# A change to a kernel

A Trainium2 kernel in Tile for eight cores. Each change is traced through the code before it is run; then its result is given, and at the end why.

## The inputs

From the reference program:

~~~python
kernel_name = 'mk_flamingo_gated_d1_seqx_r4_957b65'
~~~

The reference program's inputs, by name, type and shape, before any split over the cores:

~~~text
x: bfloat16 [4, 512, 512]
ctx_2048: bfloat16 [4, 1601, 512]
g_xattn: bfloat16 [1]
g_ffn: bfloat16 [1]
L0_xattn_q_w: bfloat16 [512, 512]
L0_xattn_q_b: bfloat16 [512]
L0_xattn_k_w: bfloat16 [512, 512]
L0_xattn_k_b: bfloat16 [512]
L0_xattn_v_w: bfloat16 [512, 512]
L0_xattn_v_b: bfloat16 [512]
L0_xattn_k_img_w: bfloat16 [512, 512]
L0_xattn_k_img_b: bfloat16 [512]
L0_xattn_v_img_w: bfloat16 [512, 512]
L0_xattn_v_img_b: bfloat16 [512]
L0_xattn_o_w: bfloat16 [512, 512]
L0_xattn_o_b: bfloat16 [512]
L0_xattn_norm_q_w: bfloat16 [512]
L0_xattn_norm_k_w: bfloat16 [512]
L0_xattn_norm_k_img_w: bfloat16 [512]
L0_ffn_w_gate: bfloat16 [512, 8]
L0_ffn_w_gate_up: bfloat16 [8, 512, 512]
L0_ffn_w_down: bfloat16 [8, 256, 512]
L0_ffn_w_sh_gate_up: bfloat16 [512, 2048]
L0_ffn_w_sh_down: bfloat16 [1024, 512]
~~~

## The kernel

This version passes the check below. Lines that stand in the diff are not repeated here, as marked.

~~~python
import concourse.bass as bass
import concourse.tile as tile
from concourse import mybir
from concourse.libnrt import PhysicalAddress, get_dma_mask_from_physical
from concourse.masks import make_identity
from contextlib import ExitStack
F32 = mybir.dt.float32
BF = mybir.dt.bfloat16
AF = mybir.ActivationFunctionType
OP = mybir.AluOpType
H = 512
NH = 16
HD = 32
IMG = 257
TXTH = 672
QC = 128
NC = 2
E = 8
LIM = 76.0
NBO = 7
def input_shard_spec():
    return {
        "x": (("core_a", "core_b"), "hbm", None),
        "ctx_2048": (("core_a", "core_b"), None, None),
    }
def kernel(tc, ins, outs):
    nc = tc.nc
    out = outs[0]
    with ExitStack() as st:
# ... lines 30 to 53 stand in the diff
        ctx = ins["ctx_2048"][0]
        cn_ = pc.tile([128, 8, H], BF, name="cn", tag="big0")
        cn = cn_[:, 0:NBO, :]
        ident = pc.tile([128, 128], BF, name="ident")
        make_identity(nc, ident[:])
        nc.vector.memset(cn[:, NBO - 1, :], 0.0)
        wnat = {}
        def load_w(name, eng):
            nat = pc.tile([128, 4, 512], BF, name="wnat", tag=f"wgu{7 - len(wnat)}")
            eng.dma_start(out=nat[:], in_=ins[name][:, :].rearrange("(o p) c -> p o c", p=128))
            wnat[name] = nat
        names = ["L0_xattn_norm_k_w", "L0_xattn_k_b", "L0_xattn_norm_q_w", "L0_xattn_norm_k_img_w",
                 "L0_xattn_k_img_b", "L0_xattn_v_b", "L0_xattn_v_img_b"]
        NKW, KB, NQW, NKIW, KIB, VB, VIB = range(7)
        vrow = pc.tile([8, H], BF, name="vrow")
        gt = pc.tile([128, 2], BF, name="gt")
        qb_bc = pc.tile([128, H], BF, name="qb_bc")
        ob_bc = pc.tile([128, H], BF, name="ob_bc")
        xs = pc.tile([128, NC, H], BF, name="xs")
        for i, n in enumerate(names):
            nc.scalar.dma_start(out=vrow[i:i + 1, :], in_=ins[n][:].unsqueeze(0))
        nc.scalar.dma_start(out=qb_bc[:], in_=ins["L0_xattn_q_b"][:].partition_broadcast(128))
        nc.scalar.dma_start(out=xs[:], in_=ins["x"][0].rearrange("(t p) c -> p t c", p=128))
        load_w("L0_xattn_k_w", nc.sync)
        nc.sync.dma_start(out=cn[:, 1:6, :], in_=ctx[bass.ds(par * TXTH + IMG, 640), :].rearrange("(b p) c -> p b c", p=128))
        nc.sync.dma_start(out=cn[0:32, 6, :], in_=ctx[bass.ds(par * TXTH + IMG + 640, 32), :])
        load_w("L0_xattn_q_w", nc.sync)
        nc.sync.dma_start(out=cn[64:65, 6, :], in_=ctx[256:257, :])
        nc.sync.dma_start(out=cn[:, 0, :], in_=ctx[bass.ds(par * 128, 128), :])
        load_w("L0_xattn_v_w", nc.sync)
        load_w("L0_xattn_k_img_w", nc.sync)
        load_w("L0_xattn_v_img_w", nc.sync)
        load_w("L0_xattn_o_w", nc.sync)
        nc.gpsimd.dma_start(out=gt[:, 0:1], in_=ins["g_xattn"][:].partition_broadcast(128))
        nc.gpsimd.dma_start(out=gt[:, 1:2], in_=ins["g_ffn"][:].partition_broadcast(128))
# ... lines 89 to 97 stand in the diff
            for j in range(4):
                nc.gpsimd.memset(hs[j * 32:(j + 1) * 32, oc, oc * 4 + j:oc * 4 + j + 1], 1.0)
        V = pc.tile([128, NBO + 1, NH, 33], BF, name="V")
        nc.gpsimd.memset(V[:, 0:6, :, 32:33], 1.0)
        nc.gpsimd.memset(V[:, 6:8, :, :], 0.0)
        nc.gpsimd.memset(V[0:64, 6, :, 32:33], 1.0)
        nc.gpsimd.memset(V[64:65, 7, :, 32:33], 1.0)
        iota = pc.tile([128, E], F32, name="iota")
        nc.gpsimd.iota(iota[:], [[1, E]], base=0, channel_multiplier=0, allow_small_or_imprecise_dtypes=True)
        kk = pc.tile([128, 8, NH], F32, name="kk")
        nc.vector.memset(kk[:, 6:8, :], 0.0)
        sq_ = pc.tile([128, 4, 896], BF, name="sq", tag="big2")
        sq = sq_[:, :, 0:840]
        nc.vector.memset(sq[:, :, 800:840], 0.0)
        ssk = pc.tile([128, 8], F32, name="ssk")
        nc.vector.memset(ssk[:], 1.0)
        nlk = pc.tile([128, 1], F32, name="nlk")
        nc.vector.memset(nlk[:], 0.0)
        nlq = pc.tile([128, 1], F32, name="nlq")
        nc.vector.memset(nlq[:], 0.0)
        tg = pc.tile([128, NC], F32, name="tg")
        nc.scalar.activation(tg[:], gt[:], AF.Tanh)
        cnt = [0]
        def evict(out_, in_):
            cnt[0] += 1
            if cnt[0] % 2 == 0:
                nc.vector.tensor_copy(out_, in_)
            else:
                nc.scalar.copy(out_, in_)
# ... lines 127 to 140 stand in the diff
        def layernorm(dst, src):
            stats = small.tile([128, 6], F32, name="stats", tag="stats")
            nc.vector.bn_stats(stats[:], src)
            mv = small.tile([128, 2], F32, name="mv", tag="mv")
            nc.vector.bn_aggr(mv[:], stats[:])
            ve = small.tile([128, 1], F32, name="ve", tag="ve")
            nc.vector.tensor_scalar_add(ve[:], mv[:, 1:2], 1e-5)
            rs = small.tile([128, 1], F32, name="rs", tag="rs")
            rsqrt(rs[:], ve[:])
# ... lines 150 to 159 stand in the diff
        qsm = pc.tile([128, 4], F32, name="qsm")
        vbs = pc.tile([128, 4], F32, name="vbs")
        cT = pc.tile([128, 4, 1024], BF, name="cT", tag="big1")
        qss = pc.tile([128, NC, NH], F32, name="qss")
        def ctx_t(b):
            rows = 65 if b == 6 else 128
            t = tp_tile()
            for cc in range(4):
                nc.tensor.transpose(t[:, cc * 128:cc * 128 + rows], cn[0:rows, b, cc * 128:(cc + 1) * 128], ident[0:rows, 0:rows])
            evict(cT[:, :, b * 128:b * 128 + rows], t[:, 0:512].rearrange("p (c k) -> p c k", c=4)[:, :, 0:rows])
        def vectors():
            t = tp_tile()
            for oc in range(4):
# ... lines 173 to 189 stand in the diff
                for cc in range(4):
                    nc.tensor.matmul(kp[:, oc:oc + 1], w[:, cc, oc * 128:(oc + 1) * 128], cT[:, cc, 832:833],
# ... lines 192 to 199 stand in the diff
            for i, b in enumerate(blks):
                c0, rows = {6: (768, 32), 7: (768, 65)}.get(b, (b * 128, 128))
                for oc in range(4):
                    nc.tensor.matmul(ssp[0:rows, i * 16:(i + 1) * 16], sq[:, oc, c0:c0 + rows], hs[:, oc, :],
                                     start=first, stop=i == len(blks) - 1 and oc == 3, skip_group_check=True)
                    first = False
            parts, c0 = [], blks[0]
            n = len(blks) - 1
            parts.append((slice(0, 128), slice(c0, c0 + n), ssp[:, 0:n * 16].rearrange("p (b h) -> p b h", h=NH)))
            lr = slice(0, 32) if blks[-1] == 6 else slice(64, 65)
# ... lines 210 to 220 stand in the diff
            if i == 0:
                nc.vector.reduce_max(nrm[:, 0, :], kk[:].rearrange("p b h -> p h b"), axis=mybir.AxisListType.X)
            t = tp_tile()
            nc.tensor.transpose(t[0:NH, 0:128], nrm[:, i, :], ident[:])
            nc.vector.reduce_max(dst[0:NH, :], t[0:NH, 0:128], axis=mybir.AxisListType.X)
        def x_t(c):
            xn = small.tile([128, H], BF, name="xn", tag="xn")
            layernorm(xn[:], xs[:, c, :])
            t = tp_tile()
            for cc in range(4):
                nc.tensor.transpose(t[:, cc * 128:(cc + 1) * 128], xn[:, cc * 128:(cc + 1) * 128], ident[:])
            xnT = small.tile([128, 4, QC], BF, name="xnT", tag="aT")
            evict(xnT[:], t[:, 0:512].rearrange("p (c k) -> p c k", c=4))
            return xnT
# ... lines 235 to 243 stand in the diff
            nc.vector.tensor_scalar_add(ss[:], ss[:], 512e-6)
            rq = small.tile([128, 1], F32, name="rq", tag="rq")
            rsqrt(rq[:], ss[:])
            qn = small.tile([128, H], BF, name="qn", tag="attn")
            nc.vector.tensor_scalar_mul(qn[:], qf[:], rq[:])
            return qn
        def q_t(c, qn):
# ... lines 251 to 265 stand in the diff
            for oc in range(4):
                nc.tensor.matmul(qs_ps[:, 0:NH], sqq[:, oc, :], hs[:, oc, :], start=oc == 0, stop=oc == 3)
            nc.vector.tensor_copy(qss[:, c, :], qs_ps[:, 0:NH])
        def vproj(b, w):
            vp = pp_tile()
            n = 32 if b == 6 else 128
            for cc in range(4):
                nc.tensor.matmul(vp[0:n, :], cT[:, cc, b * 128:b * 128 + n], w[:, cc, :], start=cc == 0, stop=cc == 3)
            evict(V[0:n, b, :, 0:32], vp[0:n, :].rearrange("p (h d) -> p h d", h=NH))
        def vlone(w):
            vp = pp_tile()
# ... lines 277 to 291 stand in the diff
                self.acc, self.fresh, self.queue = {}, {}, []
            def unit(self, kind, g):
                bank, slot = self.banks(kind, g)
                if bank not in self.acc:
# ... lines 296 to 318 stand in the diff
        att0 = Attention(0, lambda kind, g: divmod(kind * 4 + g, 3), 3)
        with tc.manual_schedule(engines={mybir.EngineType.PE}):
            wkT = transpose_w("L0_xattn_k_w")
# ... lines 322 to 361 stand in the diff
                lambda: qsums(0, qT[0]),
                lambda: qsums(1, qT[1]),
# ... lines 364 to 383 stand in the diff
                pa_ = PhysicalAddress.from_phys(me ^ 1)
# ... lines 385 to 399 stand in the diff
        wg = pc.tile([128, 4, E], BF, name="wg")
        nc.sync.dma_start(out=wg[:], in_=ins["L0_ffn_w_gate"][:, :].rearrange("(c p) e -> p c e", p=128))
        nc.sync.dma_start(out=wsg[:], in_=ins["L0_ffn_w_sh_gate_up"][:, :].rearrange("(c p) f -> p c f", p=128))
        nc.sync.dma_start(out=wsd[:], in_=ins["L0_ffn_w_sh_down"][:, :].rearrange("(c p) f -> p c f", p=128))
        wgu = []
        for e in range(E):
            w = pc.tile([128, 4, 512], BF, name=f"wgu{e}", tag=f"wgu{e}")
            nc.sync.dma_start(out=w[:], in_=ins["L0_ffn_w_gate_up"][e].rearrange("(c p) f -> p c f", p=128))
            nc.sync.dma_start(out=wdn[:, e], in_=ins["L0_ffn_w_down"][e].rearrange("(c p) f -> p c f", p=128))
            wgu.append(w)
        def head_t(attn, aT, g):
            t = tb()
            nc.tensor.transpose(t[:, 0:128], attn[:, g * 128:(g + 1) * 128], ident[:])
# ... lines 413 to 424 stand in the diff
                nc.vector.reciprocal(rc[:, 0:n], att0.acc[i][:, 0:n, :, 32:33])
                nc.vector.tensor_tensor(tmp[:, i * 3:i * 3 + n], att0.acc[i][:, 0:n, :, 0:32], rc[:, 0:n].broadcast_to([128, n, 4, HD]), OP.mult)
            attn = small.tile([128, H], BF, name="attn", tag="attn")
            nc.vector.tensor_add(attn[:].rearrange("p (g h d) -> p g h d", g=4, h=4), tmp[:, 0:4], tmp[:, 4:8])
            aT = small.tile([128, 4, QC], BF, name="aT", tag="aT")
            for g in range(4):
                head_t(attn, aT, g)
            return aT
        def attention1():
            attn = small.tile([128, H], BF, name="attn", tag="attn")
# ... lines 435 to 442 stand in the diff
                head_t(attn, aT, g)
            return aT
        def attention_safe(c):
            aT = small.tile([128, 4, QC], BF, name="aT", tag="aT")
            attn = small.tile([128, H], BF, name="attn", tag="attn")
# ... lines 448 to 459 stand in the diff
                    t = tb()
                    for j in range(4):
                        nc.tensor.transpose(t[:, j * 128:(j + 1) * 128], mr[:, j * 128:(j + 1) * 128], ident[:])
                    mq = small.tile([128, 4], F32, name="mq", tag="ls")
                    nc.vector.reduce_max(mq[:], t[:, 0:512].rearrange("p (j k) -> p j k", j=4), axis=mybir.AxisListType.X)
                    mb = small.tile([128, 4], BF, name="mb", tag="comb")
                    nc.vector.tensor_copy(mb[:], mq[:])
                    bc = sp()
                    for j in range(4):
                        nc.tensor.matmul(bc[:, j * 128:(j + 1) * 128], mb[:, j:j + 1].broadcast_to([128, 128]), ident[:], start=True, stop=True)
# ... lines 470 to 487 stand in the diff
                head_t(attn, aT, g)
            return aT
# ... lines 490 to 496 stand in the diff
            o = sp()
            for cc in range(4):
                nc.tensor.matmul(o[:], aT[:, cc, :], woT[:, cc, :], start=cc == 0, stop=cc == 3)
            xb = small.tile([128, H], F32, name="xb", tag="xb")
            nc.vector.scalar_tensor_tensor(xb[:], ob_bc[:], tg[:, 0:1], xs[:, c], OP.mult, OP.add)
            x1 = small.tile([128, H], F32, name="x1", tag="x1")
            nc.vector.scalar_tensor_tensor(x1[:], o[:], tg[:, 0:1], xb[:], OP.mult, OP.add)
            hn = small.tile([128, H], BF, name="hn", tag="xn")
            layernorm(hn[:], x1[:])
            t = tb()
            for cc in range(4):
                nc.tensor.transpose(t[:, cc * 128:(cc + 1) * 128], hn[:, cc * 128:(cc + 1) * 128], ident[:])
            hT = small.tile([128, 4, QC], BF, name="hT", tag="hT")
            nc.vector.tensor_copy(hT[:], t[:, 0:512].rearrange("p (c k) -> p c k", c=4))
            lg = sp()
            for cc in range(4):
                nc.tensor.matmul(lg[:, 0:E], hT[:, cc, :], wg[:, cc, :], start=cc == 0, stop=cc == 3)
            ls = small.tile([128, E], F32, name="ls", tag="ls")
            nc.vector.tensor_copy(ls[:], lg[:, 0:E])
            mx = small.tile([128, E], F32, name="mx", tag="mx")
            mi = small.tile([128, E], mybir.dt.uint32, name="mi", tag="mi")
            nc.vector.max_with_indices(mx[:], mi[:], ls[:])
            mf = small.tile([128, 2], F32, name="mf", tag="mf")
            nc.vector.tensor_copy(mf[:], mi[:, 0:2])
            d = small.tile([128, 1], F32, name="d", tag="d")
            nc.vector.tensor_sub(d[:], mx[:, 0:1], mx[:, 1:2])
            w12 = small.tile([128, 2], F32, name="w12", tag="w12")
            nc.scalar.activation(w12[:, 0:1], d[:], AF.Tanh, scale=0.5)
            nc.vector.tensor_scalar(w12[:, 1:2], w12[:, 0:1], -0.25, 0.25, OP.mult, OP.add)
            nc.vector.tensor_scalar(w12[:, 0:1], w12[:, 0:1], 0.25, 0.25, OP.mult, OP.add)
            cb = small.tile([128, 2, E], F32, name="cb", tag="cb")
            for i in range(2):
                nc.vector.tensor_scalar(cb[:, i], iota[:], mf[:, i:i + 1], w12[:, i:i + 1], OP.is_equal, OP.mult)
            comb = small.tile([128, E], BF, name="comb", tag="comb")
            nc.vector.tensor_add(comb[:], cb[:, 0], cb[:, 1])
            wb = small.tile([128, E, QC], BF, name="wb", tag="wb")
            for half in range(2):
                wp = sp()
                for e in range(4):
                    nc.tensor.matmul(wp[:, e * 128:(e + 1) * 128], comb[:, half * 4 + e:half * 4 + e + 1].broadcast_to([128, 128]), ident[:],
                                     start=True, stop=True)
                nc.vector.tensor_copy(wb[:, half * 4:half * 4 + 4, :], wp[:].rearrange("p (e k) -> p e k", e=4))
            return x1, hT, wb
        units = [("s", i) for i in range(4)] + [("e", e) for e in range(E)]
# ... lines 541 to 547 stand in the diff
                            lhsT = wgu[i][:, cc, fc * 128:(fc + 1) * 128]
                        else:
                            f0 = (fc // 2) * 1024 + (i * 2 + fc % 2) * 128
                            lhsT = wsg[:, cc, f0:f0 + 128]
                        nc.tensor.matmul(gu[:, fc * QC:(fc + 1) * QC], lhsT, hT[:, cc, :], start=cc == 0, stop=cc == 3, skip_group_check=True)
                th = fpool.tile([128, 2 * QC], F32, name="th", tag="th")
                nc.scalar.activation(th[:], gu[:, 0:2 * QC], AF.Tanh, scale=0.5)
                sg = fpool.tile([128, 2 * QC], F32, name="sg", tag="sg")
                nc.vector.scalar_tensor_tensor(sg[:], th[:], 1.0, gu[:, 0:2 * QC], OP.add, OP.mult)
                act = fpool.tile([128, 2, QC], BF, name="act", tag="act")
                if kd == "e":
                    a0 = fpool.tile([128, 2, QC], BF, name="a0", tag="a0")
                    nc.vector.tensor_mul(a0[:].rearrange("p f q -> p (f q)"), gu[:, 2 * QC:], sg[:])
                    nc.vector.tensor_tensor(act[:], a0[:], wb[:, i:i + 1, :].broadcast_to([128, 2, QC]), OP.mult)
                else:
                    nc.vector.scalar_tensor_tensor(act[:].rearrange("p f q -> p (f q)"), sg[:], 0.5, gu[:, 2 * QC:], OP.mult, OP.mult)
                for fc in range(2):
                    wd = wdn[:, i, fc, :] if kd == "e" else wsd[:, i * 2 + fc, :]
                    nc.tensor.matmul(facc[:], act[:, fc, :], wd, start=ui == 0 and fc == 0, stop=ui == len(units) - 1 and fc == 1)
                yield
            mine = small.tile([128, H], BF, name="mine", tag="mine")
            nc.vector.scalar_tensor_tensor(mine[:], facc[:], tg[:, 1:2], x1[:], OP.mult, OP.add)
            return mine
        ov = out[:, :, :].rearrange("b s h -> (b s) h").rearrange("(r t p) h -> p r t h", r=8, p=128)
        def gather(c, mine, extra=False):
            every = pc.tile([128, 8, H], BF, name=f"every{c}", tag=f"big{c}")
            with tc.collective(replica_groups=groups, shared_outs=[every[:]] + ([nallq[:]] if extra else []), sems=2 if extra else 1) as cc_:
                if extra:
                    cc_.remote_dma_broadcast_einops(nallq[:], nlq[:], remote_sem=cc_.sems[1], repeat="R p f -> S p R f")
                cc_.remote_dma_broadcast_einops(every[:], mine[:], remote_sem=cc_.sems[0], repeat="R p f -> S p R f")
                if extra:
                    cc_.wait_inc(cc_.sems[1], 16, acquire=[nallq[:]])
                cc_.wait_inc(cc_.sems[0], 16, acquire=[every[:]])
            nc.sync.dma_start(out=ov[:, :, c], in_=every[:])
        def run(gen):
            try:
                while True:
                    next(gen)
            except StopIteration as stop:
                return stop.value
        a0 = attention0_rest()
        second = attention1()
        ch0 = chain(0, a0)
        first = ffn(0, *ch0)
        step = 0
        while True:
            try:
                next(second)
            except StopIteration as stop:
# ... lines 597 to 603 stand in the diff
        bnd = pc.tile([128, 2], F32, name="bnd")
        nc.vector.reduce_max(bnd[:, 0:1], nallk[:, :, 0], axis=mybir.AxisListType.X)
        nc.vector.reduce_max(bnd[:, 1:2], nallq[:, :, 0], axis=mybir.AxisListType.X)
        bprod = pc.tile([128, 1], BF, name="bprod")
        nc.vector.tensor_mul(bprod[:], bnd[:, 0:1], bnd[:, 1:2])
        t = tb()
        nc.tensor.transpose(t[0:1, 0:128], bprod[:], ident[:])
        bmax = pc.tile([1, 1], F32, name="bmax")
        nc.vector.reduce_max(bmax[:], t[0:1, 0:128], axis=mybir.AxisListType.X)
        flag = pc.tile([1, 1], mybir.dt.int32, name="flag")
        nc.vector.tensor_scalar(flag[:], bmax[:], LIM * LIM, None, OP.is_gt)
        m1 = run(ffn(1, *ch1))
        gather(1, m1)
        unsafe = nc.values_load(flag[0:1, 0:1], min_val=0, max_val=1)
        with tc.If(unsafe != 0):
            for c in range(NC):
                a = attention_safe(c)
                gather(c, run(ffn(c, *chain(c, a))))
~~~

## The check

Each version is built for the chip and then run in the instruction-level simulator with its race detector on. The run must end, and the outputs must be finite and agree with the reference within bounds. A version can fail by a data race, a semaphore race, a deadlock, NaN or inf, wrong values, a read of memory that it has not written, or a refusal by the build. The simulator fills memory that was never written with NaN and refuses most reads of bytes that still belong to an earlier tile. Tile gives a tile its slot at its first write; tiles of one tag take their slots in the order in which the code first writes them, while other ready work may be reordered; a deadlock over slots is found when the kernel is built.

## Change 1, to the kernel above

~~~diff
--- before.py
+++ after.py
@@ -30,24 +30,33 @@
         pc = st.enter_context(tc.tile_pool(name="const", bufs=1))
         wtp = st.enter_context(tc.tile_pool(name="wtp", bufs=3))
         small = st.enter_context(tc.tile_pool(name="small", bufs=2))
-        ppool = st.enter_context(tc.tile_pool(name="pp", bufs=6))
+        ppool = st.enter_context(tc.tile_pool(name="pp", bufs=4))
         fpool = st.enter_context(tc.tile_pool(name="ff", bufs=2))
-        ps = st.enter_context(tc.tile_pool(name="ps", bufs=4, space=bass.MemoryType.PSUM))
+        ps = st.enter_context(tc.tile_pool(name="ps", bufs=2, space=bass.MemoryType.PSUM))
         pa = st.enter_context(tc.tile_pool(name="pa", bufs=1, space=bass.MemoryType.PSUM))
+        half = []
+        def s_half():
+            if not half:
+                t = ps.tile([128, 2, 512], F32, name="s", tag="s")
+                half.extend([t[:, 1], t[:, 0]])
+            return half.pop()
+        cctr = [0]
         def sp():
-            return ps.tile([128, 512], F32, name="s", tag="s")
+            cctr[0] += 1
+            return pa.tile([128, 512], F32, name="gu", tag=f"acc{1 + cctr[0] % 2}")
         def tb():
-            return ps.tile([128, 1024], BF, name="tb", tag="s")
+            cctr[0] += 1
+            return pa.tile([128, 1024], BF, name="tb", tag=f"acc{1 + cctr[0] % 2}")
         tctr = [0]
-        slots = [(ps, "s"), (pa, "acc0"), (ps, "s"), (pa, "acc1"), (ps, "s"), (pa, "acc2"), (ps, "s"), (pa, "facc")]
+        slots = ["s", "acc0", "s", "acc1", "s", "acc2", "s", "facc"]
+        def pp_tile():
+            tag = slots[tctr[0] % len(slots)]
+            tctr[0] += 1
+            if tag == "s":
+                return s_half()
+            return pa.tile([128, 512], F32, name="pp", tag=tag)[:]
         def tp_tile():
-            pool, tag = slots[tctr[0] % len(slots)]
-            tctr[0] += 1
-            return pool.tile([128, 1024], BF, name="tb", tag=tag)
-        def pp_tile():
-            pool, tag = slots[tctr[0] % len(slots)]
-            tctr[0] += 1
-            return pool.tile([128, 512], F32, name="pp", tag=tag)
+            return pp_tile().bitcast(BF)
         pid = nc.sync.partition_id()
         par = pid % 2
         groups = [list(range(8))]
@@ -89,9 +98,10 @@
         nc.gpsimd.dma_start(out=ob_bc[:], in_=ins["L0_xattn_o_b"][:].partition_broadcast(128))
         negh = pc.tile([128, 16], F32, name="negh")
         nc.vector.memset(negh[:], -0.5)
-        qbd = [pc.tile([128, 4, 4 * QC], BF, name=f"qbd{c}") for c in range(NC)]
-        for c in range(NC):
-            nc.gpsimd.memset(qbd[c][:], 0.0)
+        qbt = [pc.tile([128, 4, 4 * QC], BF, name=f"qbt{c}") for c in range(NC)]
+        qbi = [pc.tile([128, 4, 4 * QC], BF, name=f"qbi{c}") for c in range(NC)]
+        for t_ in qbt + qbi:
+            nc.gpsimd.memset(t_[:], 0.0)
         hs = pc.tile([128, 4, NH], BF, name="hs")
         nc.gpsimd.memset(hs[:], 0.0)
         for oc in range(4):
@@ -127,14 +137,14 @@
         def transpose_w(name):
             nat = wnat[name]
             wT = wtp.tile([128, 4, H], BF, name="wT", tag="wT")
-            for half in range(2):
+            for hf in range(2):
                 t = tp_tile()
-                tv = t[:].rearrange("p (c o k) -> p c o k", c=2, o=4)
+                tv = t.rearrange("p (c o k) -> p c o k", c=2, o=4)
                 for cc in range(2):
                     for oc in range(4):
-                        c0 = (half * 2 + cc) * 128
+                        c0 = (hf * 2 + cc) * 128
                         nc.tensor.transpose(tv[:, cc, oc], nat[:, oc, c0:c0 + 128], ident[:])
-                evict(wT[:, half * 2:half * 2 + 2, :], t[:].rearrange("p (c o) -> p c o", c=2))
+                evict(wT[:, hf * 2:hf * 2 + 2, :], t.rearrange("p (c o) -> p c o", c=2))
             return wT
         def rsqrt(out_, in_, p0=0):
             nc.gpsimd.tensor_tensor(out_, in_, negh[p0:p0 + in_.shape[0], 0:in_.shape[-1]], op=OP.pow)
@@ -150,10 +160,15 @@
             nc.vector.tensor_scalar(dst, src, mv[:, 0:1], rs[:], OP.subtract, OP.mult)
         kT = pc.tile([128, 4, 800], BF, name="kT")
         nc.vector.memset(kk[:, 0:6, :], 0.0)
-        kM = pc.tile([128, 4, 66], BF, name="kM")
-        rk = pc.tile([128, 8], F32, name="rk")
-        rkp = pc.tile([128, 8], F32, name="rkp")
+        kMt = pc.tile([128, 4, 66], BF, name="kMt")
+        kMi = pc.tile([128, 4, 66], BF, name="kMi")
+        nc.gpsimd.memset(kMt[:], 0.0)
+        nc.gpsimd.memset(kMi[:], 0.0)
+        ones = pc.tile([128, 128], BF, name="ones")
+        nc.gpsimd.memset(ones[:], 1.0)
         rk2 = pc.tile([128, 8], F32, name="rk2")
+        qst = pc.tile([128, 4], F32, name="qst")
+        qsi = pc.tile([128, 4], F32, name="qsi")
         nrm = pc.tile([128, 2, NH], BF, name="nrm")
         vcol = pc.tile([128, 4, 8], F32, name="vcol")
         qsc = pc.tile([128, 4], F32, name="qsc")
@@ -173,17 +188,29 @@
                 nc.tensor.transpose(t[:, oc * 8:oc * 8 + 7], vrow[0:7, oc * 128:(oc + 1) * 128], ident[0:7, 0:7])
             nc.vector.tensor_copy(vcol[:, :, 0:7], t[:, 0:32].rearrange("p (o v) -> p o v", v=8)[:, :, 0:7])
             nc.vector.tensor_scalar_mul(qsc[:], vcol[:, :, NQW], float(512.0 / (32.0 ** 0.5)))
+            nc.vector.tensor_mul(qst[:], qsc[:], vcol[:, :, NKW])
+            nc.vector.tensor_mul(qsi[:], qsc[:], vcol[:, :, NKIW])
             nc.vector.tensor_max(qsm[:], vcol[:, :, NKW], vcol[:, :, NKIW])
             nc.vector.scalar_tensor_tensor(qsm[:], vcol[:, :, NKW], -1.0, qsm[:], OP.mult, OP.max)
             nc.vector.scalar_tensor_tensor(qsm[:], vcol[:, :, NKIW], -1.0, qsm[:], OP.mult, OP.max)
+            nc.vector.tensor_mul(qsm[:], qsm[:], qsc[:])
             nc.vector.tensor_add(vbs[:], vcol[:, :, VB], vcol[:, :, VIB])
-        def kproj(w, bi, wi, oc, c0, n):
-            kp = pp_tile()
-            for cc in range(4):
-                nc.tensor.matmul(kp[:, 0:n], w[:, cc, oc * 128:(oc + 1) * 128], cT[:, cc, c0:c0 + n], start=cc == 0, stop=cc == 3)
-            bias = vcol[:, oc, bi:bi + 1]
-            nc.scalar.activation(sq[:, oc, c0:c0 + n], kp[:, 0:n], AF.Square, bias=bias)
-            nc.vector.tensor_scalar(kT[:, oc, c0:c0 + n], kp[:, 0:n], bias, vcol[:, oc, wi:wi + 1], OP.add, OP.mult)
+        def key_scale(c0, n):
+            ss = pp_tile()
+            for oc in range(4):
+                nc.tensor.matmul(ss[:, 0:n], ones[:], sq[:, oc, c0:c0 + n], start=oc == 0, stop=oc == 3)
+            se = small.tile([128, 336], F32, name="se", tag="se")
+            nc.vector.tensor_scalar_add(se[:, 0:n], ss[:, 0:n], 512e-6)
+            rkb = small.tile([128, 336], F32, name="rkb", tag="rkb")
+            nc.gpsimd.tensor_tensor(rkb[:, 0:n], se[:, 0:n], negh[:, 0:1].broadcast_to([128, n]), op=OP.pow)
+            return rkb
+        def kproj(w, bi, oc, c0, n, kp):
+            for cc in range(4):
+                nc.tensor.matmul(kp, w[:, cc, oc * 128:(oc + 1) * 128], cT[:, cc, c0:c0 + n], start=cc == 0, stop=cc == 3, skip_group_check=True)
+            nc.scalar.activation(sq[:, oc, c0:c0 + n], kp, AF.Square, bias=vcol[:, oc, bi:bi + 1])
+        def kstore(bi, kps, rkb, c0, n):
+            for oc in range(4):
+                nc.vector.scalar_tensor_tensor(kT[:, oc, c0:c0 + n], kps[oc], vcol[:, oc, bi:bi + 1], rkb[:, 0:n], OP.add, OP.mult)
         def klone(w):
             kp = pp_tile()
             for oc in range(4):
@@ -192,8 +219,11 @@
                                      start=cc == 0, stop=cc == 3, skip_group_check=True)
             kb = small.tile([128, 4], F32, name="kb", tag="mq")
             nc.vector.tensor_add(kb[:], kp[:, 0:4], vcol[:, :, KIB])
-            nc.vector.tensor_mul(kM[:, :, 64], kb[:], vcol[:, :, NKIW])
             nc.vector.tensor_mul(sq[:, :, 832], kb[:], kb[:])
+            return kb
+        def klone_store(kb):
+            rkb = key_scale(832, 1)
+            nc.vector.tensor_scalar_mul(kMi[:, :, 64], kb[:], rkb[:, 0:1])
         def ksums(blks):
             ssp = pp_tile()
             first = True
@@ -210,11 +240,8 @@
             parts.append((lr, slice(blks[-1], blks[-1] + 1), ssp[lr, n * 16:(n + 1) * 16].rearrange("p (b h) -> p b h", h=NH)))
             for r, cs, src in parts:
                 nc.vector.reduce_sum(ssk[r, cs], src, axis=mybir.AxisListType.X)
-            for r, cs, src in parts:
                 nc.vector.tensor_scalar_add(ssk[r, cs], ssk[r, cs], 512e-6)
-                rsqrt(rk[r, cs], ssk[r, cs], r.start)
-            for r, cs, src in parts:
-                nc.vector.tensor_mul(rk2[r, cs], rk[r, cs], rk[r, cs])
+                nc.vector.reciprocal(rk2[r, cs], ssk[r, cs])
                 w = cs.stop - cs.start
                 nc.vector.tensor_tensor(kk[r, cs, :], src, rk2[r, cs].unsqueeze(2).broadcast_to([r.stop - r.start, w, NH]), OP.mult)
         def norm_max(i, dst):
@@ -235,9 +262,9 @@
         def qproj(c, xnT, wqT):
             q_ps = pp_tile()
             for cc in range(4):
-                nc.tensor.matmul(q_ps[:], xnT[:, cc, :], wqT[:, cc, :], start=cc == 0, stop=cc == 3)
+                nc.tensor.matmul(q_ps, xnT[:, cc, :], wqT[:, cc, :], start=cc == 0, stop=cc == 3)
             qf = small.tile([128, H], F32, name="qf", tag="xb")
-            nc.vector.tensor_add(qf[:], q_ps[:], qb_bc[:])
+            nc.vector.tensor_add(qf[:], q_ps, qb_bc[:])
             ss = small.tile([128, 1], F32, name="ss", tag="ss")
             junk = small.tile([128, H], BF, name="junk", tag="xn")
             nc.scalar.activation(junk[:], qf[:], AF.Square, accum_out=ss[:])
@@ -251,15 +278,17 @@
             t = tp_tile()
             for oc in range(4):
                 nc.tensor.transpose(t[:, oc * 128:(oc + 1) * 128], qn[:, oc * 128:(oc + 1) * 128], ident[:])
-            qT = small.tile([128, 4, QC], BF, name="qT", tag="hT")
-            nc.vector.tensor_tensor(qT[:], t[:, 0:512].rearrange("p (o k) -> p o k", o=4), qsc[:].unsqueeze(2).broadcast_to([128, 4, QC]), OP.mult)
-            for j in range(4):
-                sl = slice(j * 32, (j + 1) * 32)
-                nc.vector.tensor_copy(qbd[c][sl, :, j * QC:(j + 1) * QC], qT[sl])
-            return qT
-        def qsums(c, qT):
-            qw = small.tile([128, 4, QC], F32, name="qw", tag="x1")
-            nc.vector.tensor_tensor(qw[:], qT[:], qsm[:].unsqueeze(2).broadcast_to([128, 4, QC]), OP.mult)
+            tv = t[:, 0:512].rearrange("p (o k) -> p o k", o=4)
+            for qb, w, eng in ((qbt, qst, nc.vector), (qbi, qsi, nc.gpsimd)):
+                qT = small.tile([128, 4, QC], BF, name="qT", tag="hT")
+                nc.vector.tensor_tensor(qT[:], tv, w[:].unsqueeze(2).broadcast_to([128, 4, QC]), OP.mult)
+                for j in range(4):
+                    sl = slice(j * 32, (j + 1) * 32)
+                    eng.tensor_copy(qb[c][sl, :, j * QC:(j + 1) * QC], qT[sl])
+            qw = small.tile([128, 4, QC], BF, name="qw", tag="qw")
+            nc.vector.tensor_tensor(qw[:], tv, qsm[:].unsqueeze(2).broadcast_to([128, 4, QC]), OP.mult)
+            return qw
+        def qsums(c, qw):
             sqq = small.tile([128, 4, QC], BF, name="sqq", tag="wb")
             nc.scalar.activation(sqq[:], qw[:], AF.Square)
             qs_ps = pp_tile()
@@ -277,15 +306,16 @@
             for cc in range(4):
                 nc.tensor.matmul(vp[0:65, :], cT[:, cc, 768:833], w[:, cc, :], start=cc == 0, stop=cc == 3)
             nc.scalar.copy(V[64:65, 7, :, 0:32], vp[64:65, :].rearrange("p (h d) -> p h d", h=NH))
-        for t_ in (rk, rkp):
-            nc.vector.memset(t_[:], 1.0)
         kTp = pc.tile([128, 4, 800], BF, name="kTp")
         Vp = pc.tile([128, NBO, NH, 33], BF, name="Vp")
-        rkm = pc.tile([128, 1], F32, name="rkm")
-        own = {b: (kT, [(V, b, int(b == 0))], rk[:, b:b + 1], 128, b) for b in range(6)}
-        partner = {b: (kTp, [(Vp, b, int(b == 0))], rkp[:, b:b + 1], 128, b) for b in range(6)}
-        mixed = (kM, [(V, 6, 0), (V, 7, 1)], rkm[0:65, :], 65, 0)
+        own = {b: ([(kT, qbt if b else qbi)], [(V, b, int(b == 0))], 128, b) for b in range(6)}
+        partner = {b: ([(kTp, qbt if b else qbi)], [(Vp, b, int(b == 0))], 128, b) for b in range(6)}
+        mixed = ([(kMt, qbt), (kMi, qbi)], [(V, 6, 0), (V, 7, 1)], 65, 0)
         blocks = list(own.values()) + list(partner.values()) + [mixed]
+        def scores(dst, blk, g, c):
+            ks, vl, rows, b = blk
+            for i, (kt, qb) in enumerate(ks):
+                nc.tensor.matmul(dst, kt[:, g, b * 128:b * 128 + rows], qb[c][:, g, :], start=i == 0, stop=i == len(ks) - 1)
         class Attention:
             def __init__(self, c, banks, lag):
                 self.c, self.banks, self.lag = c, banks, lag
@@ -296,23 +326,29 @@
                     self.acc[bank] = pa.tile([128, 3, 4, 33], F32, name="acc", tag=f"acc{bank % 3}")
                     self.fresh[bank] = True
                 return bank, self.acc[bank][:, slot]
-            def step(self, blk, g, last=False):
-                kt, vl, sc, rows, b = blk
-                sc_ps = sp()
-                nc.tensor.matmul(sc_ps[0:rows, :], kt[:, g, b * 128:b * 128 + rows], qbd[self.c][:, g, :], start=True, stop=True)
-                P = ppool.tile([128, 4 * QC], BF, name="P", tag="P")
-                nc.scalar.activation(P[0:rows, :], sc_ps[0:rows, :], AF.Exp, scale=sc)
-                self.queue.append((P, vl, rows, g, last))
+            def step(self, todo, last=False):
+                rows = todo[0][0][2]
+                if len(todo) == 2:
+                    sc_ps = ps.tile([128, 2, 512], F32, name="s", tag="s")
+                else:
+                    sc_ps = s_half().unsqueeze(1)
+                n = len(todo)
+                for i, (blk, g) in enumerate(todo):
+                    scores(sc_ps[0:rows, i], blk, g, self.c)
+                P = ppool.tile([128, 2, 4 * QC], BF, name="P", tag="P")
+                nc.scalar.activation(P[0:rows, 0:n], sc_ps[0:rows, 0:n], AF.Exp)
+                self.queue.append((P, todo, last))
                 if len(self.queue) > self.lag:
                     self.pv()
             def pv(self):
-                P, vl, rows, g, last = self.queue.pop(0)
-                for vt, vb, kind in vl:
-                    bank, acc = self.unit(kind, g)
-                    for j in range(4):
-                        nc.tensor.matmul(acc[:, j, :], P[0:rows, j * QC:(j + 1) * QC], vt[0:rows, vb, g * 4 + j, :],
-                                         start=self.fresh[bank], stop=last, skip_group_check=True)
-                        self.fresh[bank] = False
+                P, todo, last = self.queue.pop(0)
+                for i, ((ks, vl, rows, b), g) in enumerate(todo):
+                    for vt, vb, kind in vl:
+                        bank, acc = self.unit(kind, g)
+                        for j in range(4):
+                            nc.tensor.matmul(acc[:, j, :], P[0:rows, i, j * QC:(j + 1) * QC], vt[0:rows, vb, g * 4 + j, :],
+                                             start=self.fresh[bank], stop=last, skip_group_check=True)
+                            self.fresh[bank] = False
             def flush(self):
                 while self.queue:
                     self.pv()
@@ -322,40 +358,62 @@
             for b in [1, 2, 3, 4, 5, 6]:
                 ctx_t(b)
             vectors()
-            for c0 in (128, 464):
-                for oc in range(4):
-                    kproj(wkT, KB, NKW, oc, c0, 336)
+            kA = [pp_tile()[:, 0:336] for _ in range(4)]
+            for oc in range(4):
+                kproj(wkT, KB, oc, 128, 336, kA[oc])
+            kB = []
+            for oc in range(2):
+                kB.append(pp_tile()[:, 0:336])
+                kproj(wkT, KB, oc, 464, 336, kB[oc])
+            rkb = key_scale(128, 336)
+            kstore(KB, kA, rkb, 128, 336)
+            for oc in range(2, 4):
+                kB.append(pp_tile()[:, 0:336])
+                kproj(wkT, KB, oc, 464, 336, kB[oc])
             wqT = transpose_w("L0_xattn_q_w")
+            rkb = key_scale(464, 336)
+            kstore(KB, kB, rkb, 464, 336)
             xnT = [x_t(0), None]
             qn = [qproj(0, xnT[0], wqT), None]
-            ksums([1, 2, 3, 4, 5, 6])
+            wvT = transpose_w("L0_xattn_v_w")
             xnT[1] = x_t(1)
-            wvT = transpose_w("L0_xattn_v_w")
             ctx_t(0)
+            qT = [None, None]
+            vproj(1, wvT)
+            qT[0] = q_t(0, qn[0])
             qn[1] = qproj(1, xnT[1], wqT)
-            qT = [None, None]
-            qT[0] = q_t(0, qn[0])
-            vproj(1, wvT)
-            slots[:] = [(pa, "facc"), (ps, "s")]
+            vproj(2, wvT)
+            slots[:] = ["facc", "s"]
             hold = {}
             def late_t(key, name):
                 hold[key] = transpose_w(name)
             def late_q(c):
                 qT[c] = q_t(c, qn[c])
+            def late_ki():
+                kp = pp_tile()
+                hold["kp"] = [kp[:, oc * 128:(oc + 1) * 128] for oc in range(4)]
+                for oc in range(4):
+                    kproj(hold["ki"], KIB, oc, 0, 128, hold["kp"][oc])
+            def late_ks():
+                rkb = key_scale(0, 128)
+                kstore(KIB, hold["kp"], rkb, 0, 128)
+            def late_kl():
+                hold["kb"] = klone(hold["ki"])
             fill = [
+                lambda: vproj(3, wvT),
                 lambda: late_t("ki", "L0_xattn_k_img_w"),
-                lambda: vproj(2, wvT),
-                lambda: [kproj(hold["ki"], KIB, NKIW, oc, 0, 128) for oc in (0, 1)],
-                lambda: [kproj(hold["ki"], KIB, NKIW, oc, 0, 128) for oc in (2, 3)],
-                lambda: klone(hold["ki"]),
-                lambda: vproj(3, wvT),
-                lambda: ksums([0, 7]),
                 lambda: vproj(4, wvT),
+                late_ki,
                 lambda: late_t("vi", "L0_xattn_v_img_w"),
+                late_ks,
                 lambda: vproj(5, wvT),
+                late_kl,
                 lambda: vproj(6, wvT),
+                lambda: klone_store(hold["kb"]),
                 lambda: vproj(0, hold["vi"]),
                 lambda: vlone(hold["vi"]),
+                lambda: ksums([1, 2, 3, 4, 5, 6]),
+                lambda: ksums([0, 7]),
                 lambda: norm_max(0, nlk),
                 lambda: late_q(1),
                 lambda: late_t("o", "L0_xattn_o_w"),
@@ -364,20 +422,19 @@
             ]
             for b in (1, 2, 3, 4, 5, 0):
                 for g in range(4):
-                    att0.step(own[b], g)
+                    att0.step([(own[b], g)])
                     if fill:
                         fill.pop(0)()
             nc.vector.tensor_max(nrm[:, 1, :], qss[:, 0, :], qss[:, 1, :])
             norm_max(1, nlq)
             woT = hold["o"]
-        nc.vector.tensor_copy(kM[:, :, 0:32], kT[:, :, 768:800])
+        nc.vector.tensor_copy(kMt[:, :, 0:32], kT[:, :, 768:800])
         nallk = pc.tile([128, 8, 1], F32, name="nallk")
         nallq = pc.tile([128, 8, 1], F32, name="nallq")
-        with tc.collective(replica_groups=groups, shared_outs=[kTp[:], Vp[:], rkp[:], nallk[:]], sems=4) as cc_:
+        with tc.collective(replica_groups=groups, shared_outs=[kTp[:], Vp[:], nallk[:]], sems=3) as cc_:
             pairs = [
                 (0, kTp[:].rearrange("p b k -> p (b k)"), kT[:].rearrange("p b k -> p (b k)")),
-                (1, rkp[:], rk[:]),
-                (2, Vp[:].rearrange("p b h d -> p (b h d)"), V[:, 0:NBO].rearrange("p b h d -> p (b h d)")),
+                (1, Vp[:].rearrange("p b h d -> p (b h d)"), V[:, 0:NBO].rearrange("p b h d -> p (b h d)")),
             ]
             for arm in tc.SwitchCoreId([mybir.EngineType.Pool], n=128):
                 me = int(arm) % 128
@@ -385,15 +442,12 @@
                 mask = get_dma_mask_from_physical(me, me ^ 1)
                 for i, dst, src in pairs:
                     cc_.remote_dma(dst, src, remote_sem=cc_.sems[i], pid=pa_.pnc, routing_id=pa_.rid, dma_engine_mask=mask)
-            cc_.remote_dma_broadcast_einops(nallk[:], nlk[:], remote_sem=cc_.sems[3], repeat="R p f -> S p R f")
-            cc_.wait_inc(cc_.sems[3], 16, acquire=[nallk[:]])
-            for (i, dst, src), tl in zip(pairs, (kTp, rkp, Vp)):
+            cc_.remote_dma_broadcast_einops(nallk[:], nlk[:], remote_sem=cc_.sems[2], repeat="R p f -> S p R f")
+            cc_.wait_inc(cc_.sems[2], 16, acquire=[nallk[:]])
+            for (i, dst, src), tl in zip(pairs, (kTp, Vp)):
                 cc_.wait_inc(cc_.sems[i], 16, acquire=[tl[:]])
-        nc.vector.tensor_copy(kM[:, :, 32:64], kTp[:, :, 768:800])
+        nc.vector.tensor_copy(kMt[:, :, 32:64], kTp[:, :, 768:800])
         nc.vector.tensor_copy(V[32:64, 6, :, :], Vp[0:32, 6, :, :])
-        nc.vector.tensor_copy(rkm[0:32, :], rk[0:32, 6:7])
-        nc.vector.tensor_copy(rkm[32:64, :], rkp[0:32, 6:7])
-        nc.vector.tensor_copy(rkm[64:65, :], rk[64:65, 7:8])
         wdn = pc.tile([128, E, 2, 512], BF, name="wdn")
         wsg = pc.tile([128, 4, 2048], BF, name="wsg")
         wsd = pc.tile([128, 8, 512], BF, name="wsd")
@@ -413,12 +467,12 @@
             nc.vector.tensor_scalar_add(aT[:, g, :], t[:, 0:128], vbs[:, g:g + 1])
         def attention0_rest():
             for b in (1, 2, 3, 4, 5, 0):
-                for g in range(4):
-                    att0.step(partner[b], g)
-            for g in range(4):
-                att0.step(mixed, g, last=True)
+                for g in (0, 2):
+                    att0.step([(partner[b], g), (partner[b], g + 1)])
+            for g in (0, 2):
+                att0.step([(mixed, g), (mixed, g + 1)], last=True)
             att0.flush()
-            tmp = pc.tile([128, 9, 4, HD], F32, name="tmp9", tag="tmp9")
+            tmp = pc.tile([128, 9, 4, HD], F32, name="tmp9", tag="big2")
             for i in range(3):
                 n = 3 if i < 2 else 2
                 rc = small.tile([128, 3, 4, 1], F32, name="rc", tag="rc")
@@ -435,8 +489,8 @@
             aT = small.tile([128, 4, QC], BF, name="aT", tag="aT")
             att = Attention(1, lambda kind, g: (3 * g, kind), 2)
             for g in range(4):
-                for i, blk in enumerate(blocks):
-                    att.step(blk, g, last=i == len(blocks) - 1)
+                for i in range(0, len(blocks), 2):
+                    att.step([(blk, g) for blk in blocks[i:i + 2]], last=i == len(blocks) - 1)
                     yield
                 att.flush()
                 normalise(attn, att.acc[3 * g], g)
@@ -448,12 +502,13 @@
             for g in range(4):
                 m = pc.tile([128, 2, 512], F32, name="m", tag="big2")
                 nc.vector.memset(m[:], -3.0e38)
-                for bi, (kt, vl, sc, rows, b) in enumerate(blocks):
-                    s = sp()
-                    nc.tensor.matmul(s[0:rows, :], kt[:, g, b * 128:b * 128 + rows], qbd[c][:, g, :], start=True, stop=True)
+                for blk in blocks:
+                    vl, rows = blk[1], blk[2]
+                    s = s_half()
+                    scores(s[0:rows, :], blk, g, c)
                     parts = [(slice(0, 64), 0), (slice(64, 65), 1)] if len(vl) == 2 else [(slice(0, 128), vl[0][2])]
                     for sl, kind in parts:
-                        nc.vector.scalar_tensor_tensor(m[sl, kind, :], s[sl, :], sc[sl], m[sl, kind, :], OP.mult, OP.max)
+                        nc.vector.tensor_tensor(m[sl, kind, :], s[sl, :], m[sl, kind, :], OP.max)
                 for kind in range(2):
                     mr = ppool.tile([128, 512], BF, name="mr", tag="P")
                     nc.vector.tensor_copy(mr[:], m[:, kind, :])
@@ -470,18 +525,19 @@
                     nc.vector.tensor_copy(m[:, kind, :], bc[:])
                 acc = pa.tile([128, 3, 4, 33], F32, name="acc", tag="acc0")
                 first = True
-                for bi, (kt, vl, sc, rows, b) in enumerate(blocks):
-                    s = sp()
-                    nc.tensor.matmul(s[0:rows, :], kt[:, g, b * 128:b * 128 + rows], qbd[c][:, g, :], start=True, stop=True)
-                    P = ppool.tile([128, 4 * QC], BF, name="P", tag="P")
+                for bi, blk in enumerate(blocks):
+                    vl, rows = blk[1], blk[2]
+                    s = s_half()
+                    scores(s[0:rows, :], blk, g, c)
+                    P = ppool.tile([128, 2, 4 * QC], BF, name="P", tag="P")
                     sh = small.tile([128, 512], F32, name="sh", tag="xb")
                     parts = [(slice(0, 64), 0), (slice(64, 65), 1)] if len(vl) == 2 else [(slice(0, 128), vl[0][2])]
                     for sl, kind in parts:
-                        nc.vector.scalar_tensor_tensor(sh[sl, :], s[sl, :], sc[sl], m[sl, kind, :], OP.mult, OP.subtract)
-                    nc.scalar.activation(P[0:rows, :], sh[0:rows, :], AF.Exp)
+                        nc.vector.tensor_tensor(sh[sl, :], s[sl, :], m[sl, kind, :], OP.subtract)
+                    nc.scalar.activation(P[0:rows, 0], sh[0:rows, :], AF.Exp)
                     for j in range(4):
                         for vt, vb, kind in vl:
-                            nc.tensor.matmul(acc[:, kind, j, :], P[0:rows, j * QC:(j + 1) * QC], vt[0:rows, vb, g * 4 + j, :],
+                            nc.tensor.matmul(acc[:, kind, j, :], P[0:rows, 0, j * QC:(j + 1) * QC], vt[0:rows, vb, g * 4 + j, :],
                                              start=first, stop=bi == len(blocks) - 1, skip_group_check=True)
                             first = False
                 normalise(attn, acc, g)
@@ -490,7 +546,7 @@
         def normalise(attn, acc, g):
             rc = small.tile([128, 3, 4, 1], F32, name="rc", tag="rc")
             nc.vector.reciprocal(rc[:, 0:2], acc[:, 0:2, :, 32:33])
-            tmp = pc.tile([128, 2, 4, HD], F32, name="tmp", tag="tmp9")
+            tmp = pc.tile([128, 2, 4, HD], F32, name="tmp", tag="big2")
             nc.vector.tensor_tensor(tmp[:], acc[:, 0:2, :, 0:32], rc[:, 0:2].broadcast_to([128, 2, 4, HD]), OP.mult)
             nc.vector.tensor_add(attn[:, g * 128:(g + 1) * 128].rearrange("p (h d) -> p h d", h=4), tmp[:, 0], tmp[:, 1])
         def chain(c, aT):
@@ -541,7 +597,7 @@
         def ffn(c, x1, hT, wb):
             facc = pa.tile([128, 512], F32, name="facc", tag="facc")
             for ui, (kd, i) in enumerate(units):
-                gu = pa.tile([128, 512], F32, name="gu", tag=f"acc{1 + ui % 2}")
+                gu = sp()
                 for fc in range(4):
                     for cc in range(4):
                         if kd == "e":
@@ -597,7 +653,7 @@
                 a1 = stop.value
                 break
             step += 1
-            if step % 6 == 0:
+            if step % 3 == 0:
                 next(first)
         ch1 = chain(1, a1)
         gather(0, run(first), extra=True)
~~~

### Trace

1. Hunks in order.
- Pools: `pp` bufs 6 to 4. `ps` goes from 4 one-bank buffers to 2 buffers of `[128, 2, 512]` F32. `s_half` hands out the two halves of one "s" tile. `sp`/`tb` move to `acc1`/`acc2`. `pp_tile` rotates 8 tags and `tp_tile` bitcasts it.
- `qbd` becomes `qbt` and `qbi`, zeroed on GpSimd.
- `transpose_w`: rename, and `t` is now an access pattern.
- `rk`, `rkp` and `kM` go; `kMt`, `kMi`, `ones`, `qst`, `qsi` come.
- `vectors` fills `qst`/`qsi`; `key_scale`, the new `kproj` and `kstore` appear; `klone` is split; `ksums` uses `reciprocal`.
- `qproj`/`q_t`/`qsums`: two weighted copies of q, and `qw` in its own tag.
- Block tuples, `scores`, and a paired `step`/`pv`.
- Prologue order with `kA`, `kB`; the fill list.
- Collective: one fewer pair, sems 4 to 3.
- `attention0_rest`, `attention1` and `attention_safe` in pairs; temporaries move to `big2`; `ffn` uses `sp()`; interleave 6 to 3.

2. PSUM size. An "s" tile is 2·512·4 = 4096 bytes per partition, so 2 banks; two buffers take 4 banks. `acc0`, `acc1`, `acc2`, `facc` take one each. The total is 8, and the Trainium skill gives 8 banks of 2 KiB per partition, so it fits exactly. Each half starts on a bank boundary, so one matmul stays in one bank.

3. What `s_half` really yields: `half.extend([t[:, 1], t[:, 0]])` then `half.pop()`. Calls 1 and 2 share a tile, 3 and 4 the next. A tile's slot is free only after every access to both halves. Question: can a long-lived half pin a slot that a later tile needs? The prologue is the place to count, since `manual_schedule` covers PE there.

4. Counting `tctr`, with tag = `slots[tctr % 8]` over `s, acc0, s, acc1, s, acc2, s, facc`:
- `transpose_w` of k: 0 s, 1 acc0.
- `ctx_t` for blocks 1 to 6: 2 s, 3 acc1, 4 s, 5 acc2, 6 s, 7 facc.
- `vectors`: 8 s.
- `kA`: 9 acc0, 10 s, 11 acc1, 12 s.
- `kB[0]`: 13 acc2; `kB[1]`: 14 s.
- `key_scale(128, 336)`: 15 facc.
- `kB[2]`: 16 s; `kB[3]`: 17 acc0.
- `transpose_w` of q: 18 s, 19 acc1.
- `key_scale(464, 336)`: 20 s.

The line `wkT = transpose_w("L0_xattn_k_w")` stands at line 321 of the old file and the hunk begins at 322, so no call is hidden between. The printed helpers each take the number of tiles counted; the new `kproj` takes none, since `kp` is passed in.

5. Pairing of the s calls: S0 = (0, 2), S1 = (4, 6), S2 = (8, 10), S3 = (12, 14), S4 = (16, 18), S5 = (20, next). So S2 holds the `vectors` transposes and `kA[1]`; S3 holds `kA[3]` and `kB[1]`; S4 holds `kB[2]` and the first half of the q-weight transposes; S5 holds the sum of `key_scale(464, 336)`.

6. First batch. When `kA` and the first two of `kB` are live, S2 and S3 fill both buffers. The sum of `key_scale(128, 336)` is in `facc`, whose previous tenant is `ctx_t(6)`, already evicted by `evict`. The sum is formed, `se` and `rkb` follow, and `kstore(KB, kA, rkb, 128, 336)` reads all four of `kA`. That frees S2, `acc0` and `acc1`. S3 stays because `kB[1]` is not yet read by its own `kstore`. `kB[2]` opens S4 in S2's slot. `kB[3]` takes `acc0`, freed by `kA[0]`. This batch closes without a cycle.

7. Second batch. Call 18 uses S4's other half; call 19 takes `acc1`, freed by `kA[2]`. Call 20 opens S5, written first by `nc.tensor.matmul(ss[:, 0:n], ones[:], ...)`. Which slot is free? S3 is held by `kB[1]`, S4 by `kB[2]`. Both are read last in `kstore(KB, kB, rkb, 464, 336)`, by `nc.vector.scalar_tensor_tensor(kT[:, oc, c0:c0 + n], kps[oc], ..., rkb[:, 0:n], ...)`. That instruction needs `rkb`, written by the GpSimd `pow` from `se`, which is written by `tensor_scalar_add(se[:, 0:n], ss[:, 0:n], ...)`, which reads S5.

So S5 waits for S3 or S4 to be released; their release waits for the second `kstore`; that waits for `rkb`; that waits for S5. The cycle is closed by data dependencies, and reordering ready work cannot break it: S3 and S4 are both written first before S5 in the tag's order.

8. Could S4 not yet be placed when S5 asks? Tiles of one tag are first written in code order, so S3 and S4 precede S5. Could a half be released alone? The slot belongs to the tile `t`, one allocation of tag "s"; the halves are only views of it. Neither escape holds. The four halves and four single banks hold eight units, and the live count (four `kB`, one sum) would fit; it is the pairing of `kB[1]` with `kA[3]` and of `kB[2]` with the transposes that spends both two-bank slots.

9. Remaining places, briefly. GpSimd operands: `se`, `rkb`, `qT`, `qbi` and `negh` are SBUF, so the Trainium skill's ban on GpSimd touching PSUM is kept. The `qT` copies to `qbi` read SBUF as well.

`kMi` and `kMt` columns not stored are zeroed first by memset. In `kMt`, columns 0:32 and 32:64 are copied before `mixed` is used; column 64 stays zero while `kMi[:, :, 64]` carries the lone key, so the two-matmul sum is right.

10. Collective: sems 0 and 1 for `kTp` and `Vp`, 2 for `nallk`; three in all, matching `sems=3`. Each wait is on its own semaphore. `key_scale(832, 1)` reads column 832 of `sq`, which `klone` writes.

11. `big2` holds `sq` at 4·896·2 = 7168 bytes; `tmp9` needs 9·4·32·4 = 4608 and `m` 4096, so the slot does not grow. The full SBUF total is not formed here.

12. Weighing. The scalings and the semaphores close. The finding of step 7 holds on every schedule and is met while slots are assigned, before simulation. The forecast is a deadlock over the "s" slots at `key_scale(464, 336)`, found when the kernel is built.

Verdict before the run: it deadlocks (chance of passing: 4 in 100).

### Result

The version deadlocked.

~~~text
concourse.bass_interp.DeadlockException: Deadlock detected!
Tile s_374 (needed by I-375, InstMatmult from kernel.py::201) is waiting for a slot of tag 's' (without tag= or offset=, a tile's tag is its name) of pool 'ps' (bufs=2); all of that tag's slots are held by s_297, s_342.
Tile wgu2_1209 (needed by I-1210, InstDMACopy from kernel.py::461) is waiting for a slot of tag 'wgu2' (without tag= or offset=, a tile's tag is its name) of pool 'const' (bufs=1); all of that tag's slots are held by wnat_152.
Tile wgu3_1212 (needed by I-1213, InstDMACopy from kernel.py::461) is waiting for a slot of tag 'wgu3' (without tag= or offset=, a tile's tag is its name) of pool 'const' (bufs=1); all of that tag's slots are held by wnat_150.
Tile wgu4_1215 (needed by I-1216, InstDMACopy from kernel.py::461) is waiting for a slot of tag 'wgu4' (without tag= or offset=, a tile's tag is its name) of pool 'const' (bufs=1); all of that tag's slots are held by wnat_148.
Tile wgu5_1218 (needed by I-1219, InstDMACopy from kernel.py::461) is waiting for a slot of tag 'wgu5' (without tag= or offset=, a tile's tag is its name) of pool 'const' (bufs=1); all of that tag's slots are held by wnat_146.
If the tiles on a line above must be live at the same time, raise bufs= for their tag or give some of them another tag.
Core 0, ins I-376, InstMatmult from kernel.py::201 deadlocked waiting for instruction I-375, InstMatmult from kernel.py::201 to start in instruction I-376
Core 0, ins I-377, InstMatmult from kernel.py::201 deadlocked waiting for instruction I-376, InstMatmult from kernel.py::201 to start in instruction I-377
Core 0, ins I-380, InstTensorScalarPtr from kernel.py::203 deadlocked waiting for instruction I-378, InstMatmult from kernel.py::201 to complete in instruction I-380
Core 0, ins I-382, InstTensorTensor from kernel.py::205 deadlocked waiting for instruction I-380, InstTensorScalarPtr from kernel.py::203 to complete in instruction I-382
[cut]
~~~

## Trying a fix

Step 7 found this cycle. Matmul I-375 of `key_scale(464, 336)` opens s_374, its S5; the holders s_297 and s_342 are its S3 and S4. I-380 and I-382 are `se` and the `pow`, and the `wgu` lines wait behind them. The message is cut.

~~~diff
--- before.py
+++ after.py
@@ -371,7 +371,7 @@
                 kB.append(pp_tile()[:, 0:336])
                 kproj(wkT, KB, oc, 464, 336, kB[oc])
-            wqT = transpose_w("L0_xattn_q_w")
             rkb = key_scale(464, 336)
             kstore(KB, kB, rkb, 464, 336)
+            wqT = transpose_w("L0_xattn_q_w")
             xnT = [x_t(0), None]
             qn = [qproj(0, xnT[0], wqT), None]
~~~

Call 18, the sum, now takes the unused half of the tile of `kB[2]`. The second `kstore` frees both two-bank slots before call 20, now a transpose, opens a tile. Later calls keep their numbers; counting the fill list, `late_ki` holds one slot while the other turns, and its sum falls in `facc`. Values have not been run yet, so a hidden second fault is the main risk. Chance of passing: 82 in 100.

The patched version passed the check.

The run confirms that moving `wqT` below the second `kstore` removes the slot cycle, and that nothing behind it fails the check; the patched version was not run on a chip. The patch cures the fault and keeps the two-bank tiles. It gives up having the q-weight transposes ahead of the second sum: their second half, call 20, now waits for a slot that the second `kstore` frees.

## Why change 1 failed

The rule comes from the code and the message: a two-bank "s" tile keeps its slot until both halves are read, so a result must not need a new slot while every holder waits for that result.

Before the change, `ps` had four one-bank buffers, each freed by its own readers. `kproj` also stored `kT` from its own product and bias, with no key sum to wait for.

On a chip. The build stops while the instructions are being ordered, so no program exists and nothing reaches a chip.

The trace in hindsight. The forecast was right, by the true cause. One detail of step 1 is false: `attention_safe` does not go in pairs. It still takes one block at a time, each in one `s_half()`, and uses only `P[0:rows, 0]`; the pairs are in `attention0_rest` and `attention1`. The forecast did not rest on that.

Step 7 decided it, resting on the counts of steps 4 and 5. The result bears out step 8: neither reordering nor release of one half opened the cycle.

Step 12 says "The scalings and the semaphores close", yet no step worked through the scalings; that part was a guess, supported afterwards by the pass of the patched version. The trace never ran the fill list, where `kp` stays live between `late_ki` and `late_ks`. The first try counted it: the patched version leaves the numbers of those calls as they were, and it passed.

To carry over. When single-bank PSUM tiles become halves of a shared tile under a rotating tag list, write down which two uses share each tile and check that the slots of the tag are never all held by tiles whose release waits for a result that itself needs a new tile of that tag; repeat the count after any reordering of the calls.
